# A change to a kernel

A Trainium2 kernel in raw Bass. Each change is traced through the code before it is run; then its result is given, and at the end why.

## The inputs

From the reference program:

~~~python
kernel_name = 'mk_conv_seq_d4_conv_nhwc384_r4_cfc780'
~~~

The reference program's inputs, by name, type and shape:

~~~text
x: float32 [16, 56, 56, 96]
L0_conv_mask_matrix: float32 [1024, 1, 49, 49]
L0_conv_norm1_scale: float32 [96]
L0_conv_norm1_bias: float32 [96]
L0_conv_qkv_w: float32 [96, 288]
L0_conv_qkv_b: float32 [288]
L0_conv_rel_bias_table: float32 [169, 12]
L0_conv_proj_w: float32 [96, 96]
L0_conv_proj_b: float32 [96]
L0_conv_norm2_scale: float32 [96]
L0_conv_norm2_bias: float32 [96]
L0_conv_mlp_w1: float32 [96, 384]
L0_conv_mlp_b1: float32 [384]
L0_conv_mlp_w2: float32 [384, 96]
L0_conv_mlp_b2: float32 [96]
L1_conv_norm1_w: float32 [96]
L1_conv_norm1_b: float32 [96]
L1_conv_qkv_w: float32 [96, 288]
L1_conv_qkv_b: float32 [288]
L1_conv_rel_bias_table: float32 [169, 12]
L1_conv_proj_w: float32 [96, 96]
L1_conv_proj_b: float32 [96]
L1_conv_norm2_w: float32 [96]
L1_conv_norm2_b: float32 [96]
L1_conv_mlp_w1: float32 [96, 384]
L1_conv_mlp_b1: float32 [384]
L1_conv_mlp_w2: float32 [384, 96]
L1_conv_mlp_b2: float32 [96]
L2_conv_norm1_w: float32 [96]
L2_conv_norm1_b: float32 [96]
L2_conv_qkv_w: float32 [288, 96]
L2_conv_qkv_b: float32 [288]
L2_conv_rel_bias_table: float32 [169, 12]
L2_conv_proj_w: float32 [96, 96]
L2_conv_proj_b: float32 [96]
L2_conv_norm2_w: float32 [96]
L2_conv_norm2_b: float32 [96]
L2_conv_fc1_w: float32 [384, 96]
L2_conv_fc1_b: float32 [384]
L2_conv_fc2_w: float32 [96, 384]
L2_conv_fc2_b: float32 [96]
L3_conv_ln1_g: float32 [96]
L3_conv_ln1_b: float32 [96]
L3_conv_qkv_w: float32 [96, 288]
L3_conv_qkv_b: float32 [288]
L3_conv_proj_w: float32 [96, 96]
L3_conv_proj_b: float32 [96]
L3_conv_rpb_table: float32 [169, 4]
L3_conv_ln2_g: float32 [96]
L3_conv_ln2_b: float32 [96]
L3_conv_fc1_w: float32 [96, 384]
L3_conv_fc1_b: float32 [384]
L3_conv_ln3_g: float32 [384]
L3_conv_ln3_b: float32 [384]
L3_conv_fc2_w: float32 [384, 96]
L3_conv_fc2_b: float32 [96]
~~~

## The kernel

This version passes the check below. Parts that the changes do not touch are left out, as marked.

~~~python
import numpy as np
import concourse.bass as bass
from concourse import mybir
from contextlib import ExitStack
F32 = mybir.dt.float32
ALU = mybir.AluOpType
ACT = mybir.ActivationFunctionType
AX = mybir.AxisListType
B, H, W, C = 16, 56, 56, 96
WS, SHIFT = 7, 3
N = WS * WS
NWR = H // WS
PAIRS_IMG = NWR * NWR // 2
ROW2 = 64
IMGS = 4
GROUPS = B // IMGS
NP = IMGS * PAIRS_IMG
QUAD = 4
NQ = NP // QUAD
HID = 4 * C
HC = HID // 128
LAYERS = 4
EPS = 1e-5
HEADS = [12, 12, 12, 4]
KEYROW = 4 * N
TABLE = 2 * WS - 1
P = 128
# ... lines 28 to 42 left out
class Unit:
    def __init__(self, index, count, offset=0):
        self.base, self.count, self.offset = index, count, offset
        self.static = isinstance(index, int)
    def __add__(self, d):
        return Unit(self.base, self.count, self.offset + d)
    def __sub__(self, d):
        return self + -d
    @property
    def index(self):
        return self.base + self.offset
    @property
    def done(self):
        return self.count + self.offset + 1
def constants():
# ... lines 58 to 62 left out
    half = (np.arange(2 * N) // N)[:, None]
# ... lines 64 to 83 left out
def build(nc, d, x_in, out):
    ctx = ExitStack()
    with ctx:
        def sb(name, shape):
            return ctx.enter_context(nc.sbuf_tensor(name, shape, F32))
        def sem(name):
            return ctx.enter_context(nc.semaphore(name))
        x = sb("x", [P, 2 * NP, C])
        mask0 = sb("mask0", [P, NP, N])
        mv = sb("mv", [P, NP, 2])
# ... lines 94 to 97 left out
        bst = sb("bst", [P, 2, QUAD, 6])
        agg = sb("agg", [P, 2, QUAD, 2])
# ... lines 100 to 112 left out
        gb = sb("gb", [C, LAYERS, 4])
        gb3 = sb("gb3", [P, 2, HC])
        bias = [sb(f"bias{l}", [P, 1 if l == 0 else 4, HEADS[l] * N]) for l in range(LAYERS)]
        hT = sb("hT", [C + 1, 2, 2, 2, N])
        QT = sb("QT", [P, 2, 3, 2, ROW2])
# ... lines 118 to 120 left out
        OT = sb("OT", [C + 1, 2, P])
# ... lines 122 to 124 left out
        h4 = sb("h4", [C + 1, 2, QUAD, P])
        G = sb("G", [P, 2, HC, QUAD * P])
# ... lines 127 to 132 left out
        def lend(of, rows, shape):
            flat, at = room[of]
            size = int(np.prod(shape))
            room[of][1] += size
            assert room[of][1] <= flat.shape[1]
            keys = "abcd"[:len(shape)]
            return flat[0:rows, at:at + size].rearrange(
                f"p ({' '.join(keys)}) -> p {' '.join(keys)}", **dict(zip(keys, shape)))
        S = lend("gl", P, [2, 12 * N])
        E = lend("gl", P, [2, 12 * N])
        Ot = lend("G", P, [2, C])
        xn = lend("G", P, [2, C])
        PT = lend("G", 2 * N, [2, 6, 2, N])
        Kbd = lend("G", P, [2, 2, 4, N])
        QT3 = lend("G", C, [2, 2, ROW2])
        room["G"][1] -= 2 * 2 * ROW2
        masked_bias = [lend("gl", P, [12, N]), lend("G", P, [12, N])]
        mask4 = G[:, 0, 0, 0:4 * N].rearrange("p (a b) -> p a b", a=4)
        ps = ctx.enter_context(nc.psum_tensor("ps", [P, 8, 512], F32))
        s_const = sem("const_loaded")
        s_braw = sem("bias_raw_loaded")
        s_braw0 = sem("first_bias_raw_loaded")
        s_bsec = sem("bias_raw_copied")
        s_tab = sem("bias_tables_ready")
        s_memset = sem("pads_set")
        s_x = sem("x_loaded")
        s_out = sem("x_stored")
        s_fin = sem("group_finished")
        a_xn, a_t1, a_ht, a_qkv, a_q, a_k, a_v, a_sc = (sem(n) for n in (
            "xn_ready", "xnT_done", "hT_ready", "qkv_done", "q_ready", "k_ready", "v_ready", "scores_done"))
        a_mb, a_bi, a_mx, a_sub, a_exp, a_pta, a_ptb, a_pte, a_pv = (sem(n) for n in (
            "bias_masked", "biased", "max_ready", "sub_ready", "exp_ready", "PT_first_done", "PT_second_done", "PT_ready", "pv_done"))
        a_rec, a_o, a_ot, a_ote, a_y, a_res = (sem(n) for n in (
            "recip_ready", "o_ready", "OT_done", "OT_ready", "y_done", "residual_done"))
        s_ones = sem("output_pads_set")
        s_stand = sem("waits_held")
        (x_bn, x_agg, x_mv), (a_bn, a_agg, a_mv), (m_bn, m_agg, m_mv) = (
            [sem(f"{when}_{what}") for what in ("bn_stats_done", "bn_aggr_done", "mean_var_kept")]
            for when in ("load", "attention", "mlp"))
        s_chain = sem("norm_chain")
        s_nm = sem("norm_mean_ready")
        s_avg = sem("average_done")
        s_pow = sem("image_rstd_ready")
        s_ve = sem("token_var_eps_ready")
        s_rstd = sem("token_rstd_ready")
        m_xn, m_c2, m_t, m_h, m_w1, m_g, m_w2, m_res = (sem(n) for n in (
            "mlp_xn_ready", "mlp_bias_added", "mlp_xnT_done", "mlp_hT_ready", "mlp_w1_done",
            "mlp_gelu_ready", "mlp_w2_done", "mlp_residual_done"))
        l_w1, l_g, l_bn, l_mv, l_vp, l_pow, l_n, l_t, l_e = (sem(n) for n in (
            "ln3_w1_done", "ln3_gelu_ready", "ln3_bn_done", "ln3_mean_var", "ln3_var_eps", "ln3_rstd",
            "ln3_normed", "ln3_T_done", "ln3_T_ready"))
        block = ctx.enter_context(nc.Block())
        Sps = ps[:, 0:3, 0:KEYROW]
        PTps = ps[0:2 * N, 3:5, 0:6 * N].rearrange("p b (j w q) -> p b j w q", j=3, w=2)
        Kps = ps[0:C, 5, 0:2 * N].rearrange("p (w n) -> p w n", w=2)
        Vps = ps[0:2 * N, 5, 2 * N:2 * N + 2 * C].rearrange("p (w n) -> p w n", w=2)
        T1ps = ps[0:C, 6, 0:P]
        OTps = ps[0:C, 6, P:2 * P]
        Qps = ps[0:C, 6, 2 * P:2 * P + 2 * N].rearrange("p (w n) -> p w n", w=2)
        Yps = ps[:, 7, 256:256 + C]
        LAYER_WAITS = LAYERS * NP
        RSTD_PHASES = 2 * LAYERS - 2
        def steps(eng, total, base, body, skew, unroll, full):
            for i in range(-skew, full):
                body(Unit(0, base, i), i, lambda d: 0 <= i + d < total)
            with eng.Fori(full, total - skew - unroll + 1, unroll) as r:
                n = eng.snap(base + r)
                nc.disable_value_cache = False
                for j in range(unroll):
                    body(Unit(r, n, j), j, lambda d: True)
                nc.disable_value_cache = True
            for i in range(total - skew, total + skew + 1):
                body(Unit(0, base, i), i, lambda d: 0 <= i + d < total)
        def pair_steps(eng, base, body):
            steps(eng, NP, base, body, 4, 4, 8)
        def quad_steps(eng, base, body):
            steps(eng, NQ, base, body, 2, 2, 4)
        def outputs_of(nh):
            width = 2 * (C // nh) + 2
            return ps[:, 7, 0:width * nh // 2].rearrange("p (b n) -> p b n", n=width)
        def min_unit(i, top):
            return i - (i.index - top) if i.static and i.index > top else i
        def stand(eng):
            eng.sem_inc(s_stand, 1)
        def waits(eng):
            def wait(s, p):
                if not (p.static and p.index < 0):
                    eng.wait_ge(s, p.done)
            return wait
        def runs():
            A = NWR
            for r in range(WS):
# ... lines 225 to 229 left out
                for a, row in rows:
                    for w in range(2):
                        for j in range(4):
# ... lines 233 to 236 left out
                            if w:
                                yield slice(q + cut, q + WS), a, j, row, (col + cut) % W
        def tokens(sp, g, store, s):
            dram = out if store else x_in
            rows_of = x[:, bass.ds((g % 2) * NP, NP), :].rearrange("p (a j) c -> p a j c", j=4)
            n = 0
            for q, a, j, row, col in runs():
                step = a.step or 1
                count = len(range(a.start, a.stop, step))
                far = bass.AP(dram.tensor, g * (IMGS * H * W * C) + (row * W + col) * C,
                              [[C, q.stop - q.start], [step * WS * W * C, count], [1, C]])
                near = rows_of[q, a, j, :]
                dst, src = (far, near) if store else (near, far)
                sp.dma_start(dst, src).then_inc(s, 16)
                n += 1
            return n
        def masks(sp, g):
            for m in range(IMGS):
                for w in range(2):
                    src = bass.AP(d["L0_conv_mask_matrix"].tensor,
                                  (g * IMGS + m) * (2 * PAIRS_IMG * N * N) + w * N * N,
                                  [[N, N], [2 * N * N, PAIRS_IMG], [1, N]])
                    sp.dma_start(mask0[ROW2 * w:ROW2 * w + N, m * PAIRS_IMG:(m + 1) * PAIRS_IMG, :],
                                 src).then_inc(s_x, 16)
        TOK_DMAS = len(list(runs()))
        LOADS = TOK_DMAS + 2 * IMGS
        n_const = [0]
        def stage(l):
            flat = gl[:, :, :, :].rearrange("p a b c -> p (a b c)")
            return flat[:, 12 * N * l:12 * N * l + HEADS[l] * N]
        def load_bias(eng, l, loaded):
            nh = HEADS[l]
            for r in range(WS):
                staged = stage(l)[WS * r:WS * (r + 1), :].rearrange("p (h a b) -> p h a b", h=nh, a=WS)
                for rk in range(WS):
                    src = bass.AP(d[names(l)["table"]].tensor, (r + rk) * TABLE,
                                  [[1, WS], [TABLE * TABLE, nh], [1, WS]])
                    eng.dma_start(staged[:, :, rk, :], src).then_inc(loaded, 16)
        @block.sync
        def _(sp):
            def load(dst, src):
                sp.dma_start(dst, src).then_inc(s_const, 16)
                n_const[0] += 16
            nc.disable_value_cache = True
            load(ident[:, :], d["ident"])
            load(kmask[:, :, :].rearrange("p a b -> p (a b)"), d["kmask"])
            load(vmask[:, :], d["vmask"])
            load(choose[:, :], d["choose"])
            load(vones[:, :], d["vones"])
            load(average[:, :], d["average"])
            for l in range(LAYERS):
                k = names(l)
                def row(name):
                    return d[k[name]].rearrange("(a n) -> a n", a=1)
                def col(name):
                    return d[k[name]].rearrange("(n a) -> n a", a=1)
                load(wqkv[0:C, l, :], d[k["wqkv"]])
                load(wqkv[C:C + 1, l, :], row("bqkv"))
                load(wp[0:C, l, :], d[k["wp"]])
                load(wp[C:C + 1, l, :], row("bp"))
                load(w1[0:C, l, :], d[k["w1"]])
                load(w1[C:C + 1, l, :], row("c1"))
                load(w2[:, l, :, :], d[k["w2"]].rearrange("(c p) n -> p c n", p=P))
                load(c2[:, l, :], row("c2").to_broadcast([P, C]))
                for j, n in enumerate(("g1", "b1", "g2", "b2")):
                    load(gb[:, l, j:j + 1], col(n))
            for j, n in enumerate(("L3_conv_ln3_g", "L3_conv_ln3_b")):
                for c in range(HC):
                    load(gb3[:, j, c:c + 1], d[n][P * c:P * (c + 1)].rearrange("(n a) -> n a", a=1))
            sp.wait_ge(s_memset, 2)
            tokens(sp, 0, False, s_x)
            masks(sp, 0)
            load(mask4[:, :, :].rearrange("p a b -> p (a b)"), d["mask4"])
            with sp.Fori(1, GROUPS) as g:
                sp.wait_ge(s_out, (g - 1) * (16 * TOK_DMAS))
                stand(sp)
                sp.wait_ge(s_x, g * (16 * LOADS))
                stand(sp)
                tokens(sp, g, False, s_x)
                sp.wait_ge(a_res, (g - 1) * LAYER_WAITS + NP)
                stand(sp)
                masks(sp, g)
                sp.wait_ge(s_fin, g)
                stand(sp)
                tokens(sp, g - 1, True, s_out)
            sp.wait_ge(s_fin, GROUPS)
            tokens(sp, GROUPS - 1, True, s_out)
            sp.wait_ge(s_out, GROUPS * (16 * TOK_DMAS))
            stand(sp)
        @block.gpsimd
        def _(pool):
            for t in (mask0, QT, G, gl):
                pool.memset(t[:], 0.0)
            for t in (hT, OT, h4):
                pool.memset(t[:], 1.0)
            for l in range(LAYERS):
                pool.memset(bias[l][:], 0.0)
            pool.memset(eps[:], EPS)
            pool.memset(neghalf[:], -0.5).then_inc(s_memset, 1)
# ... lines 336 to 342 left out
            with pool.Fori(0, GROUPS) as g:
                xb = pool.snap((g % 2) * NP, min_val=0, max_val=NP)
                for l in range(LAYERS):
                    base = pool.snap(g * LAYER_WAITS + l * NP)
                    mbase = pool.snap(g * (LAYERS * NQ) + l * NQ)
                    def norm(k):
                        if l == 0:
                            pool.wait_ge(s_nm, g * 2 + k + 1)
                            pool.tensor_tensor(rstd[:, 0:IMGS], vpe[:, 0:IMGS], neghalf[:, 0:IMGS],
                                               ALU.pow).then_inc(s_pow, 1)
                    def token_rstd(first, phase):
                        count = (g * RSTD_PHASES + phase) * NQ
                        count = count + first.index // QUAD if first.static else pool.snap(count + first.index // QUAD)
                        four = bass.ds(first.index, QUAD)
                        pool.tensor_tensor(rstd[:, four], mv[:, four, 1], eps[:, :], ALU.add).then_inc(s_ve, 1)
                        pool.wait_ge(s_ve, count + 1)
                        stand(pool)
                        pool.tensor_tensor(rstd[:, four], rstd[:, four], neghalf[:, :], ALU.pow).then_inc(s_rstd, 1)
# ... lines 361 to 379 left out
                    norm(1)
                    mwait = waits(pool)
                    def mlp(i, j0, on):
                        s = j0 % 2
                        if on(1):
                            p = i + 1
                            mwait(m_xn, p)
                            v = x[:, bass.ds(xb + p.index * QUAD, QUAD), :]
                            b = c2[:, l, :].unsqueeze(1).to_broadcast([P, QUAD, C])
                            pool.tensor_tensor(v, v, b, ALU.add).then_inc(m_c2, 1)
                        if l < LAYERS - 1 and on(-2):
                            mwait(m_mv, i - 2)
                            token_rstd(Unit((i - 2).index * QUAD, None), 2 * l)
                        if l == LAYERS - 1 and on(0):
                            pool.wait_ge(l_vp, g * NQ + i.index + 1)
                            pool.tensor_tensor(r3[:, s, :], vp3[:, s, :], neghalf[:, 0:QUAD],
                                               ALU.pow).then_inc(l_pow, 1)
                    quad_steps(pool, mbase, mlp)
        @block.scalar
        def _(act):
            act.wait_ge(s_memset, 2)
            load_bias(act, 0, s_braw0)
            act.wait_ge(s_const, n_const[0])
            with act.Fori(0, GROUPS) as g:
                for l in range(LAYERS):
                    base = act.snap(g * LAYER_WAITS + l * NP)
                    mbase = act.snap(g * (LAYERS * NQ) + l * NQ)
                    wait = waits(act)
                    nh = HEADS[l]
                    blocks = nh // 2
                    def attend(i, j, on):
                        t, o = j % 2, (j + 1) % 2
                        if on(-1):
                            wait(a_sub, i - 1)
                            act.activation(E[:, o, 0:nh * N], S[:, o, 0:nh * N], ACT.Exp).then_inc(a_exp, 1)
                        if on(1):
                            wait(a_qkv, i + 1)
# ... lines 417 to 433 left out
                        if on(-3):
                            if not on(2):
                                wait(a_ot, i - 3)
                            act.activation(OT[0:C, o, :], OTps, ACT.Copy).then_inc(a_ote, 1)
                        if on(2):
                            act.activation(
                                hT[0:C, t, :, :, :],
                                T1ps.rearrange("p (w q) -> p w q", w=2)[:, :, 0:N].unsqueeze(2)
                                .to_broadcast([C, 2, 2, N]),
                                ACT.Identity, bias=gb[:, l, 1:2], scale=gb[:, l, 0:1]).then_inc(a_ht, 1)
                        if on(-1) and blocks > 3:
                            wait(a_ptb, i - 1)
                            act.activation(PT[:, o, 3:6, :, :], PTps[:, 1, :, :, :], ACT.Copy).then_inc(a_pte, 1)
                    pair_steps(act, base, attend)
                    mwait = waits(act)
                    lbase = g * NQ
                    def mlp(i, j0, on):
                        s = j0 % 2
                        if on(1):
                            p, t = i + 1, (s + 1) % 2
                            mwait(m_t, p)
                            mwait(m_w1, p - 2)
                            act.activation(h4[0:C, t, :, :].rearrange("p a b -> p (a b)"),
                                           ps[0:C, t, :], ACT.Identity,
                                           bias=gb[:, l, 3:4], scale=gb[:, l, 2:3]).then_inc(m_h, 1)
                        if on(0):
                            mwait(m_w1, i)
                            mwait(m_w2, i - 2)
                            func = ACT.Gelu_apprx_tanh if l == 0 else ACT.Gelu
                            act.activation(
                                G[:, s, :, :].rearrange("p c (k q) -> p c k q", q=ROW2)[:, :, :, 0:N],
                                ps[:, 2:2 + HC, 0:2 * QUAD * N].rearrange("p c (k q) -> p c k q", q=N),
                                func).then_inc(m_g, 1)
                    def mlp3(i, j0, on):
                        s = j0 % 2
                        if on(1):
                            p, t = i + 1, (s + 1) % 2
                            mwait(m_t, p)
                            mwait(m_w1, p - 2)
                            act.activation(h4[0:C, t, :, :].rearrange("p a b -> p (a b)"),
                                           ps[0:C, 0, :], ACT.Identity,
                                           bias=gb[:, l, 3:4], scale=gb[:, l, 2:3]).then_inc(m_h, 1)
                            for j in range(QUAD):
                                act.wait_ge(l_w1, (lbase + p.index) * QUAD + j + 1)
                                if j == 0 and not (p.static and p.index < 2):
                                    act.wait_ge(l_t, lbase + p.index - 1)
                                act.activation(gl[:, t, j, :], ps[:, 1 + j % 2, 0:HID],
                                               ACT.Gelu).then_inc(l_g, 1)
                        if on(0):
                            act.wait_ge(l_t, lbase + i.index + 1)
                            mwait(m_w2, i - 2)
                            for c in range(HC):
                                last = act.activation(G[:, s, c, :], ps[:, 3 + c, :], ACT.Identity,
                                                      bias=gb3[:, 1, c:c + 1], scale=gb3[:, 0, c:c + 1])
                            last.then_inc(m_g, 1)
                    quad_steps(act, mbase, mlp3 if l == LAYERS - 1 else mlp)
        @block.tensor
        def _(pe):
            pe.wait_ge(s_const, n_const[0])
            with pe.Fori(0, GROUPS) as g:
                for l in range(LAYERS):
                    base = pe.snap(g * LAYER_WAITS + l * NP)
                    mbase = pe.snap(g * (LAYERS * NQ) + l * NQ)
                    wait = waits(pe)
                    nh = HEADS[l]
                    blocks = nh // 2
                    Ops = outputs_of(nh)
                    def norm0(k):
                        for n in range(2):
                            pe.wait_ge(s_avg, g * 8 + 4 * k + 2 * n + 1)
                            pe.matmul(ps[:, 7, 0:IMGS], average[:, :], isum[:, :],
                                      start=True, stop=True).then_inc(s_avg, 1)
                    if l == 0:
                        norm0(0)
                    def attend(i, j, on):
                        t, o = j % 2, (j + 1) % 2
                        def transposed(b):
                            return pe.matmul(
                                PTps[:, b // 3, b % 3, :, :].rearrange("p w q -> p (w q)"),
                                E[:, o, 2 * N * b:2 * N * (b + 1)], choose[:, :], start=True, stop=True)
                        def scores(k):
                            for w in range(2):
                                q = QT[:, t, k, w, :] if nh == 12 else QT3[0:C, t, w, :]
                                last = pe.matmul(Sps[ROW2 * w:ROW2 * (w + 1), k, :], q,
                                                 Kbd[0:P if nh == 12 else C, t, w, :, :].rearrange("p a b -> p (a b)"),
                                                 start=True, stop=True)
                            return last
# ... lines 521 to 545 left out
                        if on(-3):
                            wait(a_o, i - 3)
                            wait(a_q, min_unit(i + 1, NP - 1))
                            pe.transpose(OTps, Ot[:, o, :], ident[:, :]).then_inc(a_ot, 1)
                        if on(2):
# ... lines 551 to 572 left out
                    if l == 0:
                        norm0(1)
                    mwait = waits(pe)
                    lbase = g * NQ
                    def second(p, t):
                        mwait(m_g, p)
                        mwait(m_res, p - 2)
                        for j in range(QUAD):
                            for c in range(HC):
                                last = pe.matmul(ps[:, 6 + t, C * j:C * (j + 1)],
                                                 G[:, t, c, P * j:P * (j + 1)], w2[:, l, c, :],
                                                 start=(c == 0), stop=(c == HC - 1))
                        last.then_inc(m_w2, 1)
                    def first(p, t, bank):
                        mwait(m_xn, p)
                        for j in range(QUAD):
                            last = pe.transpose(ps[0:C, bank, P * j:P * (j + 1)], xn4[:, t, j, :], ident[:, :])
                        last.then_inc(m_t, 1)
                    def mlp(i, j0, on):
                        s = j0 % 2
                        o = (s + 1) % 2
                        if on(1):
                            mwait(m_h, i - 1)
                            first(i + 1, o, o)
                        if on(0):
                            mwait(m_h, i)
                            mwait(m_g, i - 1)
                            for c in range(HC):
                                last = pe.matmul(
                                    ps[:, 2 + c, 0:2 * QUAD * N].rearrange("p (k q) -> p k q", q=N),
                                    w1[:, l, P * c:P * (c + 1)],
                                    h4[:, s, :, :].rearrange("p a (w q) -> p (a w) q", q=ROW2)[:, :, 0:N],
                                    start=True, stop=True)
                            last.then_inc(m_w1, 1)
                        if on(-1):
                            second(i - 1, o)
                    def mlp3(i, j0, on):
                        s = j0 % 2
                        o = (s + 1) % 2
                        if on(1):
                            p = i + 1
                            mwait(m_h, p - 1)
                            first(p, o, 0)
                            mwait(m_h, p)
                            for j in range(QUAD):
                                k = (lbase + p.index) * QUAD + j
                                if not (p.static and p.index * QUAD + j < 2):
                                    pe.wait_ge(l_g, k - 1)
                                last = pe.matmul(ps[:, 1 + j % 2, 0:HID], h4[:, o, j, :], w1[:, l, :],
                                                 start=True, stop=True).then_inc(l_w1, 1)
                            pe.wait_ge(l_w1, (lbase + p.index + 1) * QUAD)
                            pe.sem_inc(m_w1, 1)
                        if on(0):
                            pe.wait_ge(l_n, lbase + i.index + 1)
                            mwait(m_g, i - 1)
                            for j in range(QUAD):
                                for c in range(HC):
                                    last = pe.transpose(ps[:, 3 + c, P * j:P * (j + 1)],
                                                        gl[:, s, j, P * c:P * (c + 1)], ident[:, :])
                            last.then_inc(l_t, 1)
                        if on(-1):
                            second(i - 1, o)
                    quad_steps(pe, mbase, mlp3 if l == LAYERS - 1 else mlp)
        @block.vector
        def _(dve):
            dve.memset(x[:], 0.0).then_inc(s_memset, 1)
            dve.wait_ge(s_memset, 2)
            dve.wait_ge(s_const, n_const[0])
            for t in range(4):
                dve.tensor_copy(Vbd[:, t, :, :, 16:18].rearrange("p a b n -> p (a b) n"),
                                vones[:, :].unsqueeze(1).to_broadcast([2 * N, 12, 2]))
            dve.wait_ge(s_braw, 16 * (LAYERS - 1) * WS * WS)
            dve.wait_ge(s_braw0, 16 * WS * WS)
            dve.wait_ge(s_bsec, 16 * LAYERS)
            for l in range(LAYERS):
                nh = HEADS[l]
                for v in range(1 if l == 0 else 4):
                    for w in range(2):
                        r = slice(ROW2 * w, ROW2 * w + N)
                        dst = bias[l][r, v, :].rearrange("p (h k) -> p h k", k=N)
                        src = stage(l)[r, :].rearrange("p (h k) -> p h k", k=N)[:, :, ::-1]
                        if l == 0:
                            last = dve.tensor_copy(dst, src)
                        else:
                            last = dve.tensor_tensor(dst, src, mask4[r, v, :].unsqueeze(1).to_broadcast([N, nh, N]),
                                                     ALU.add)
                last.then_inc(s_tab, 1)
            dve.wait_ge(s_tab, LAYERS)
            with dve.Fori(0, GROUPS) as g:
                xb = dve.snap((g % 2) * NP, min_val=0, max_val=NP)
                dve.wait_ge(s_x, (g + 1) * (16 * LOADS))
                stand(dve)
                def stats(u, at, n, t, bn):
                    stand(dve)
                    for j in range(n):
                        last = dve.bn_stats(bst[:, t, j, :], x[:, xb + (at + j), :])
                    last.then_inc(bn, 1)
                def aggregate(u, n, t, bn, ag):
                    dve.wait_ge(bn, u.done)
                    stand(dve)
                    for j in range(n):
                        last = dve.bn_aggr(agg[:, t, j, :], bst[:, t, j, :])
                    last.then_inc(ag, 1)
                def keep(u, at, n, t, ag, kept):
                    dve.wait_ge(ag, u.done)
                    dve.tensor_copy(mv[:, bass.ds(at, n), :], agg[:, t, 0:n, :]).then_inc(kept, 1)
                def all_stats(u, at, n, t, bn, ag, kept):
                    stats(u, at, n, t, bn)
                    aggregate(u, n, t, bn, ag)
                    keep(u, at, n, t, ag, kept)
                def load_stats(i, j, on):
                    if on(0):
                        stats(i, i.index * QUAD, QUAD, j % 2, x_bn)
                    if on(-1):
                        aggregate(i - 1, QUAD, (j + 1) % 2, x_bn, x_agg)
                        keep(i - 1, (i - 1).index * QUAD, QUAD, (j + 1) % 2, x_agg, x_mv)
                steps(dve, NQ, g * NQ, load_stats, 2, 2, 2)
                for l in range(LAYERS):
                    base = dve.snap(g * LAYER_WAITS + l * NP)
                    mbase = dve.snap(g * (LAYERS * NQ) + l * NQ)
                    wait = waits(dve)
                    nh = HEADS[l]
                    kind = 0 if nh == 12 else 1
                    blocks = nh // 2
                    n = nh * N
                    dh = C // nh
                    def norm(k):
                        if l > 0:
                            dve.wait_ge(s_rstd, (g * RSTD_PHASES + 2 * l - 1 + k) * NQ)
                            stand(dve)
                            return
                        if k:
                            dve.wait_ge(a_mv, base + NP)
                        else:
                            dve.wait_ge(x_mv, (g + 1) * NQ)
                        done = g * 2 + k
                        chain = g * 8 + 4 * k
                        means = mv[:, :, 0].rearrange("p (i a) -> p i a", i=IMGS)
                        dev = vpe[:, :].rearrange("p (i a) -> p i a", i=IMGS)
                        imb = imean[:, :].unsqueeze(2).to_broadcast([P, IMGS, PAIRS_IMG])
                        ch = g * 12 + 6 * k
                        dve.reduce_sum(isum[:, :], means, axis=AX.X).then_inc(s_avg, 1)
                        dve.wait_ge(s_avg, chain + 2)
                        dve.tensor_copy(imean[:, :], ps[:, 7, 0:IMGS]).then_inc(s_chain, 1)
                        dve.wait_ge(s_chain, ch + 1)
                        dve.tensor_tensor(dev, means, imb, ALU.subtract).then_inc(s_chain, 1)
                        dve.wait_ge(s_chain, ch + 2)
                        dve.tensor_tensor(vpe[:, :], vpe[:, :], vpe[:, :], ALU.mult).then_inc(s_chain, 1)
                        dve.wait_ge(s_chain, ch + 3)
                        dve.tensor_tensor(vpe[:, :], vpe[:, :], mv[:, :, 1], ALU.add).then_inc(s_chain, 1)
                        dve.wait_ge(s_chain, ch + 4)
                        dve.reduce_sum(isum[:, :], dev, axis=AX.X).then_inc(s_avg, 1)
                        dve.wait_ge(s_avg, chain + 4)
                        dve.tensor_scalar(vpe[:, 0:IMGS], ps[:, 7, 0:IMGS], EPS, None, ALU.add).then_inc(s_nm, 1)
                        dve.tensor_copy(means, imb).then_inc(s_chain, 1)
                        dve.wait_ge(s_pow, done + 1)
                        dve.tensor_copy(dev, rstd[:, 0:IMGS].unsqueeze(2).to_broadcast([P, IMGS, PAIRS_IMG])
                                        ).then_inc(s_chain, 1)
# ... lines 731 to 733 left out
                    def normed(dst, p):
                        return dve.tensor_scalar(dst, x[:, xb + p, :], mv[:, p, 0:1], scale[:, bass.ds(p, 1)],
                                                 ALU.subtract, ALU.mult)
                    norm(0)
                    Ops = outputs_of(nh)
                    if nh == 4:
                        dve.tensor_copy(Vbd3[:, :, :, :, 48:50].rearrange("p s t w n -> p (s t w) n"),
                                        vones[:, :].unsqueeze(1).to_broadcast([2 * N, 16, 2]))
                    dve.memset(ps[:, 7, 0:256], 1.0).then_inc(s_ones, 1)
                    dve.wait_ge(s_ones, g * LAYERS + l + 1)
                    low = [None]
                    def attend(i, j, on):
# ... lines 746 to 749 left out
                        if on(-4):
                            wait(a_y, r)
                            dve.tensor_tensor(x[:, xb + r.index, :], Yps, x[:, xb + r.index, :], ALU.add).then_inc(a_res, 1)
                        if l > 0 and on(0) and j % 4 == 0:
                            low[0] = 2 * (((i.index // 4) % NWR + 1) // NWR)
                            if not i.static:
                                low[0] = dve.snap(low[0], min_val=0, max_val=2)
                        if on(0):
                            if l == 0:
                                b = masked_bias[t].rearrange("p h k -> p (h k)")
                                dve.wait_ge(a_mb, g * NP + i.index + 1)
                                if not i.static:
                                    stand(dve)
                            else:
                                b = bias[l][:, bass.ds(low[0], 2), :][:, (j % 4) // 3, :]
                            dst, scores = S[:, t, 0:n], Sps[:, 0, :]
                            if nh == 12:
                                b, dst, scores = (b.rearrange("p (g n) -> p g n", g=3),
                                                  dst.rearrange("p (g n) -> p g n", g=3), Sps)
                            wait(a_sc, i)
                            dve.tensor_tensor(dst, scores, b, ALU.add).then_inc(a_bi, 1)
                        if on(-4):
                            wait(a_res, r)
                            stats(r, r.index, 1, t, a_bn)
                        if on(-3):
                            wait(a_pv, i - 3)
                            dve.reciprocal(rec[:, 0:nh].rearrange("p (t a) -> p t a", a=2),
                                           Ops[:, :, 2 * dh:2 * dh + 2]).then_inc(a_rec, 1)
                        if on(-4):
                            aggregate(r, 1, t, a_bn, a_agg)
                        if on(-3):
                            wait(a_rec, i - 3)
                            dve.tensor_tensor(
                                Ot[:, o, :].rearrange("p (t a n) -> p t a n", t=blocks, a=2),
                                Ops[:, :, 0:2 * dh].rearrange("p t (a n) -> p t a n", a=2),
                                rec[:, 0:nh].rearrange("p (t a) -> p t a", a=2).unsqueeze(3)
# ... lines 786 to 790 left out
                        if on(1):
                            wait(a_qkv, i + 1)
                            dve.tensor_tensor(
                                Kbd[0:C, o, :, :, :], Kps.unsqueeze(2).to_broadcast([C, 2, 4, N]),
                                kmask[:, kind, :].unsqueeze(1).unsqueeze(3).to_broadcast([C, 2, 4, N]),
                                ALU.mult).then_inc(a_k, 1)
                            vb, vm = (Vbd, vmask[:, 0:16]) if nh == 12 else (Vbd3, vmask[:, 16:64])
                            dve.tensor_tensor(
                                vb[:, u, :, :, 0:2 * dh].rearrange("p t w n -> p w t n"),
                                Vps.rearrange("p w (t n) -> p w t n", t=blocks),
                                vm.unsqueeze(1).unsqueeze(1).to_broadcast([2 * N, 2, blocks, 2 * dh]),
                                ALU.mult).then_inc(a_v, 1)
                        if on(-4):
                            keep(r, r.index, 1, t, a_agg, a_mv)
                    pair_steps(dve, base, attend)
                    norm(1)
                    mwait = waits(dve)
                    lbase = dve.snap(g * NQ)
                    last_layer = l == LAYERS - 1
                    def mlp(i, j0, on):
                        s = j0 % 2
                        o = (s + 1) % 2
                        if last_layer and on(0):
                            dve.wait_ge(l_pow, lbase + i.index + 1)
                            for j in range(QUAD):
                                last = dve.tensor_scalar(gl[:, s, j, :], gl[:, s, j, :], mv3[:, s, j, 0:1],
                                                         r3[:, s, j:j + 1], ALU.subtract, ALU.mult)
                            last.then_inc(l_n, 1)
                        if on(2):
                            p = i + 2
                            mwait(m_t, p - 2)
                            for j in range(QUAD):
                                last = normed(xn4[:, s, j, :], p.index * QUAD + j)
                            last.then_inc(m_xn, 1)
                        if last_layer and on(1):
                            p = i + 1
                            for j in range(QUAD):
                                dve.wait_ge(l_g, (lbase + p.index) * QUAD + j + 1)
                                last = dve.bn_stats(bst[:, o, j, :], gl[:, o, j, :])
                            last.then_inc(l_bn, 1)
                            dve.wait_ge(l_bn, lbase + p.index + 1)
                            stand(dve)
                            for j in range(QUAD):
                                last = dve.bn_aggr(mv3[:, o, j, :], bst[:, o, j, :])
                            last.then_inc(l_mv, 1)
                            dve.wait_ge(l_mv, lbase + p.index + 1)
                            dve.tensor_scalar(vp3[:, o, :], mv3[:, o, :, 1], EPS, None, ALU.add).then_inc(l_vp, 1)
                        if on(-1):
                            p = i - 1
                            mwait(m_w2, p)
                            mwait(m_c2, p)
                            v = x[:, bass.ds(xb + p.index * QUAD, QUAD), :]
                            dve.tensor_tensor(v, ps[:, 6 + o, 0:QUAD * C].rearrange("p (a c) -> p a c", c=C), v,
                                              ALU.add).then_inc(m_res, 1)
                            if not last_layer:
                                mwait(m_res, p)
                                all_stats(p, p.index * QUAD, QUAD, o, m_bn, m_agg, m_mv)
                    quad_steps(dve, mbase, mlp)
                dve.wait_ge(m_res, (g + 1) * (LAYERS * NQ))
                for s in (m_bn, m_agg, m_mv):
                    dve.sem_inc(s, NQ)
                dve.sem_inc(s_fin, 1)
_CONST = constants()
def kernel(**inputs):
    import concourse.bacc as _bacc
    from concourse.bass_utils import run_bass_kernel_spmd as _run
    nc = _bacc.Bacc("TRN2", target_bir_lowering=False, num_devices=1)
    arrays, d = {}, {}
    def give(name, a):
        a = np.ascontiguousarray(a)
        arrays[name + "_dram"] = a
        d[name] = nc.dram_tensor(name + "_dram", a.shape, mybir.dt.from_np(a.dtype), kind="ExternalInput").ap()
# ... lines 863 to 872 left out
    out = nc.dram_tensor("out_0_dram", (B, H, W, C), F32, kind="ExternalOutput").ap()
# ... lines 874 to 877 left out
~~~

## The check

Each version is built for the chip and then run in the instruction-level simulator with its race detector on. The run must end, and the outputs must be finite and agree with the reference within bounds. A version can fail by a data race, a semaphore race, a deadlock, NaN or inf, wrong values, a read of memory that it has not written, or a refusal by the build. The simulator fills memory that was never written with NaN and refuses most reads of bytes that still belong to an earlier tile. The race detector takes semaphore waits and drains, with what follows from them, as order. Queue order serves between TensorE's matmuls and transposes, except in the row-tile case below; on another engine it does not order a compute instruction's write after an earlier compute instruction's read, whatever the distance. It also counts as data races, when nothing orders them, two engines on one PSUM bank and 32-partition quadrant, reads included; two matmuls from different row tiles of one tiling mode into one bank and quadrant; and two Pool instructions in which different Q7 cores both read or both write the same 16 partitions, the cores being counted from each operand's start partition. A wait on an engine's compute instruction covers its earlier compute instructions. Most reads of SBUF or PSUM bytes last written under another tensor's name are refused, padding included.

## Change 1, to the kernel above

~~~diff
--- before.py
+++ after.py
@@ -156,6 +156,7 @@
         s_tab = sem("bias_tables_ready")
         s_memset = sem("pads_set")
         s_x = sem("x_loaded")
+        s_next = sem("next_group_loaded")
         s_out = sem("x_stored")
         s_fin = sem("group_finished")
         a_xn, a_t1, a_ht, a_qkv, a_q, a_k, a_v, a_sc = (sem(n) for n in (
@@ -308,17 +309,18 @@
             masks(sp, 0)
             load(mask4[:, :, :].rearrange("p a b -> p (a b)"), d["mask4"])
             with sp.Fori(1, GROUPS) as g:
-                sp.wait_ge(s_out, (g - 1) * (16 * TOK_DMAS))
-                stand(sp)
-                sp.wait_ge(s_x, g * (16 * LOADS))
-                stand(sp)
                 tokens(sp, g, False, s_x)
                 sp.wait_ge(a_res, (g - 1) * LAYER_WAITS + NP)
                 stand(sp)
                 masks(sp, g)
+                sp.wait_ge(s_x, (g + 1) * (16 * LOADS))
+                sp.sem_inc(s_next, 1)
                 sp.wait_ge(s_fin, g)
                 stand(sp)
                 tokens(sp, g - 1, True, s_out)
+                sp.wait_ge(s_out, g * (16 * TOK_DMAS))
+                stand(sp)
+            sp.sem_inc(s_next, 1)
             sp.wait_ge(s_fin, GROUPS)
             tokens(sp, GROUPS - 1, True, s_out)
             sp.wait_ge(s_out, GROUPS * (16 * TOK_DMAS))
@@ -468,11 +470,6 @@
                         s = j0 % 2
                         if on(1):
                             p, t = i + 1, (s + 1) % 2
-                            mwait(m_t, p)
-                            mwait(m_w1, p - 2)
-                            act.activation(h4[0:C, t, :, :].rearrange("p a b -> p (a b)"),
-                                           ps[0:C, 0, :], ACT.Identity,
-                                           bias=gb[:, l, 3:4], scale=gb[:, l, 2:3]).then_inc(m_h, 1)
                             for j in range(QUAD):
                                 act.wait_ge(l_w1, (lbase + p.index) * QUAD + j + 1)
                                 if j == 0 and not (p.static and p.index < 2):
@@ -486,6 +483,13 @@
                                 last = act.activation(G[:, s, c, :], ps[:, 3 + c, :], ACT.Identity,
                                                       bias=gb3[:, 1, c:c + 1], scale=gb3[:, 0, c:c + 1])
                             last.then_inc(m_g, 1)
+                        if on(2):
+                            p = i + 2
+                            mwait(m_t, p)
+                            mwait(m_w1, p - 2)
+                            act.activation(h4[0:C, s, :, :].rearrange("p a b -> p (a b)"),
+                                           ps[0:C, 0, :], ACT.Identity,
+                                           bias=gb[:, l, 3:4], scale=gb[:, l, 2:3]).then_inc(m_h, 1)
                     quad_steps(act, mbase, mlp3 if l == LAYERS - 1 else mlp)
         @block.tensor
         def _(pe):
@@ -611,8 +615,6 @@
                         o = (s + 1) % 2
                         if on(1):
                             p = i + 1
-                            mwait(m_h, p - 1)
-                            first(p, o, 0)
                             mwait(m_h, p)
                             for j in range(QUAD):
                                 k = (lbase + p.index) * QUAD + j
@@ -630,6 +632,9 @@
                                     last = pe.transpose(ps[:, 3 + c, P * j:P * (j + 1)],
                                                         gl[:, s, j, P * c:P * (c + 1)], ident[:, :])
                             last.then_inc(l_t, 1)
+                        if on(2):
+                            mwait(m_h, i + 1)
+                            first(i + 2, s, 0)
                         if on(-1):
                             second(i - 1, o)
                     quad_steps(pe, mbase, mlp3 if l == LAYERS - 1 else mlp)
@@ -658,35 +663,35 @@
                                                      ALU.add)
                 last.then_inc(s_tab, 1)
             dve.wait_ge(s_tab, LAYERS)
+            def stats(u, half, at, n, t, bn):
+                stand(dve)
+                for j in range(n):
+                    last = dve.bn_stats(bst[:, t, j, :], x[:, half + (at + j), :])
+                last.then_inc(bn, 1)
+            def aggregate(u, n, t, bn, ag):
+                dve.wait_ge(bn, u.done)
+                stand(dve)
+                for j in range(n):
+                    last = dve.bn_aggr(agg[:, t, j, :], bst[:, t, j, :])
+                last.then_inc(ag, 1)
+            def keep(u, at, n, t, ag, kept):
+                dve.wait_ge(ag, u.done)
+                dve.tensor_copy(mv[:, bass.ds(at, n), :], agg[:, t, 0:n, :]).then_inc(kept, 1)
+            def all_stats(u, half, at, n, t, bn, ag, kept):
+                stats(u, half, at, n, t, bn)
+                aggregate(u, n, t, bn, ag)
+                keep(u, at, n, t, ag, kept)
+            dve.wait_ge(s_x, 16 * LOADS)
+            def load_stats(i, j, on):
+                if on(0):
+                    stats(i, 0, i.index * QUAD, QUAD, j % 2, x_bn)
+                if on(-1):
+                    aggregate(i - 1, QUAD, (j + 1) % 2, x_bn, x_agg)
+                    keep(i - 1, (i - 1).index * QUAD, QUAD, (j + 1) % 2, x_agg, x_mv)
+            steps(dve, NQ, 0, load_stats, 2, 2, 2)
             with dve.Fori(0, GROUPS) as g:
                 xb = dve.snap((g % 2) * NP, min_val=0, max_val=NP)
-                dve.wait_ge(s_x, (g + 1) * (16 * LOADS))
-                stand(dve)
-                def stats(u, at, n, t, bn):
-                    stand(dve)
-                    for j in range(n):
-                        last = dve.bn_stats(bst[:, t, j, :], x[:, xb + (at + j), :])
-                    last.then_inc(bn, 1)
-                def aggregate(u, n, t, bn, ag):
-                    dve.wait_ge(bn, u.done)
-                    stand(dve)
-                    for j in range(n):
-                        last = dve.bn_aggr(agg[:, t, j, :], bst[:, t, j, :])
-                    last.then_inc(ag, 1)
-                def keep(u, at, n, t, ag, kept):
-                    dve.wait_ge(ag, u.done)
-                    dve.tensor_copy(mv[:, bass.ds(at, n), :], agg[:, t, 0:n, :]).then_inc(kept, 1)
-                def all_stats(u, at, n, t, bn, ag, kept):
-                    stats(u, at, n, t, bn)
-                    aggregate(u, n, t, bn, ag)
-                    keep(u, at, n, t, ag, kept)
-                def load_stats(i, j, on):
-                    if on(0):
-                        stats(i, i.index * QUAD, QUAD, j % 2, x_bn)
-                    if on(-1):
-                        aggregate(i - 1, QUAD, (j + 1) % 2, x_bn, x_agg)
-                        keep(i - 1, (i - 1).index * QUAD, QUAD, (j + 1) % 2, x_agg, x_mv)
-                steps(dve, NQ, g * NQ, load_stats, 2, 2, 2)
+                next_xb = dve.snap(((g + 1) % 2) * NP, min_val=0, max_val=NP)
                 for l in range(LAYERS):
                     base = dve.snap(g * LAYER_WAITS + l * NP)
                     mbase = dve.snap(g * (LAYERS * NQ) + l * NQ)
@@ -770,7 +775,7 @@
                             dve.tensor_tensor(dst, scores, b, ALU.add).then_inc(a_bi, 1)
                         if on(-4):
                             wait(a_res, r)
-                            stats(r, r.index, 1, t, a_bn)
+                            stats(r, xb, r.index, 1, t, a_bn)
                         if on(-3):
                             wait(a_pv, i - 3)
                             dve.reciprocal(rec[:, 0:nh].rearrange("p (t a) -> p t a", a=2),
@@ -807,6 +812,10 @@
                     mwait = waits(dve)
                     lbase = dve.snap(g * NQ)
                     last_layer = l == LAYERS - 1
+                    if last_layer:
+                        dve.wait_ge(s_next, g + 1)
+                        stand(dve)
+                    next_count = dve.snap((g + 1) * NQ)
                     def mlp(i, j0, on):
                         s = j0 % 2
                         o = (s + 1) % 2
@@ -835,6 +844,10 @@
                             last.then_inc(l_mv, 1)
                             dve.wait_ge(l_mv, lbase + p.index + 1)
                             dve.tensor_scalar(vp3[:, o, :], mv3[:, o, :, 1], EPS, None, ALU.add).then_inc(l_vp, 1)
+                        if last_layer and on(0):
+                            u = Unit(0, next_count, i.index) if i.static else Unit(
+                                i.base, dve.snap(next_count + i.base), i.offset)
+                            all_stats(u, next_xb, i.index * QUAD, QUAD, s, x_bn, x_agg, x_mv)
                         if on(-1):
                             p = i - 1
                             mwait(m_w2, p)
@@ -844,7 +857,7 @@
                                               ALU.add).then_inc(m_res, 1)
                             if not last_layer:
                                 mwait(m_res, p)
-                                all_stats(p, p.index * QUAD, QUAD, o, m_bn, m_agg, m_mv)
+                                all_stats(p, xb, p.index * QUAD, QUAD, o, m_bn, m_agg, m_mv)
                     quad_steps(dve, mbase, mlp)
                 dve.wait_ge(m_res, (g + 1) * (LAYERS * NQ))
                 for s in (m_bn, m_agg, m_mv):
~~~

### Trace

1. Diff, in order.
 - New semaphore `s_next`.
 - Sync loop: the waits on `s_out` and `s_x` at the top go. A wait `s_x >= (g + 1) * (16 * LOADS)` and `sem_inc(s_next, 1)` follow `masks(sp, g)`. A wait on `s_out` closes the trip. One more `sem_inc(s_next, 1)` follows the loop.
 - Scalar `mlp3`: the h4 activation (bank 0 to `h4`) moves from `on(1)` to a later `on(2)` block, slot `s`.
 - Tensor `mlp3`: `first` into bank 0 moves to `on(2)`, after the bank 3.. transposes.
 - Vector: the helpers leave the group loop and take `half`. Group 0's stats run once before the loop, behind `s_x >= 16 * LOADS`. The per-group `s_x` wait goes. `next_xb` and `next_count` appear. The last layer waits for `s_next`, and its mlp runs `all_stats` on the next half into `bst`, `agg`, `mv`. Other callers gain `xb`.

2. Sizes: NP = 4·24 or 4·32? `PAIRS_IMG = NWR * NWR // 2` with NWR = 8 gives 32, so NP = 128 and NQ = 32. GROUPS = 4, and the sync loop has trips g = 1, 2, 3.

3. `s_next` count. The trips give 1, 2, 3, and the increment after the loop gives 4. Vector waits for g + 1 = 1, 2, 3, 4. Sync trip g needs `a_res` of group g-1's layer 0 and, from the trip before, `s_fin >= g - 1`. Both come before the Vector wait in group g-1's last layer. The fourth increment needs `s_fin >= 3` and group 2's store, both available before group 3's last mlp must proceed. No cycle here.

4. Is x's half free when a trip loads it? Trip 2 writes half 0. Trip 1 ended with `sp.wait_ge(s_out, g * (16 * TOK_DMAS))`, so group 0's store has read it. Trip 3 is the same with half 1. The bytes are safe against the stores.

5. The removed wait on `s_x`: what did it hold? Before the change, trip 1 had `sp.wait_ge(s_x, 1 * (16 * LOADS))` before `tokens(sp, 1, False, s_x)`. Group 1's increments could therefore not begin before all of group 0's had arrived. In the new code the sync queue runs `tokens(sp, 0, False, s_x)`, `masks(sp, 0)`, the `mask4` load, and then trip 1's first instruction is `tokens(sp, g, False, s_x)`. Is there any other wait between them? The only sync wait ahead is `sp.wait_ge(s_memset, 2)`, which stands before group 0's own loads. The relocated `s_x` wait in trip 1 is for 2·16·LOADS and stands after group 1's tokens and masks.

6. Who waits for group 0? Vector: `dve.wait_ge(s_x, 16 * LOADS)` and then `bn_stats` on `x[:, 0 + ...]`. LOADS = TOK_DMAS + 8. In flight on `s_x` are LOADS DMAs of group 0 and TOK_DMAS of group 1. Could group 1's increments fill the count? The Trainium skill's DMA page says completion is not FIFO per issuing engine, and that two DMAs in flight sharing one semaphore let a later one's early engine completions fill the count. For example, with one mask or token DMA of group 0 still 16 short, one token DMA of group 1 brings the value to 16·LOADS. The wait passes with some of group 0's rows not landed. Nothing closes this, so the wait can be met by different increments.

7. Do later trips have the same fault? Trip 2's tokens come after trip 1's `s_x >= 2·16·LOADS`, and trip 3's after 3·16·LOADS. Those waits are on exact totals. Only the group 0 to group 1 passage is open. The group 1 masks also wait for `a_res >= NP`, which is far later. The fault therefore lies in the TOK_DMAS token DMAs of trip 1, at the very start of the run.

8. Next-group stats into `mv`. At mlp step i, `keep` writes quads 4i..4i+3, while `normed` at the same step reads quad i+2. Quad i was read at step i-2. `keep` waits for `x_agg` on a `bn_aggr` issued later, which covers those reads. At i = 0, quad 0 was read at i = -2. At i = 31, quad 31 was read at 29. Pool's reads of `mv` end before `norm(1)`, which waits for `s_rstd >= (6g + 6)·NQ` in layer 3. Closed.

9. `bst` slots. At step i, ln3 uses slot o and the new stats slot s. Slot s was last read by ln3's `bn_aggr` at step i-1, covered by `dve.wait_ge(l_mv, ...)`. Slot o was last read by the new aggregate at step i-1, covered by `keep`'s wait on `x_agg`. `agg[s]` was read by `keep` at i-2, and the `x_bn` wait at i-1 covers that.

10. Counts. In group g, `x_bn` waits are (g+1)·32 + i + 1, after 32 from the initial run and 32 from each earlier group. Group 1's `norm(0)` waits for `x_mv >= 64`, which group 0's last layer supplies. In group 3, `next_xb` = 0 reads group 2's old, written half while nothing writes it. Harmless.

11. `mlp3` order. At i = -2 Tensor runs `first(0)`, with `m_h` of -1 skipped. Scalar waits `m_t` 0 and increments `m_h`. At i = -1 Tensor waits `m_h` 0, multiplies, then runs `first(1)`. At middle i, `first(i+2)` waits for `m_h` i+1, so bank 0 has been read, and for `m_xn` i+2, which Vector issues before its `l_g` waits of step i. `h4[s]` is rewritten after `m_w1` i. At i = 30 and 31 the `on(2)` blocks are off. Slots and order hold, with no deadlock.

12. Mask reads by Pool are partly left out. Vector's `s_nm` still follows `s_x` or `s_next`, so the printed chain carries the order for groups 1 to 3.

13. Weighing. The one fault is the first `s_x` wait on Vector, which trip 1's token DMAs can also satisfy because the guard on sync was removed. It is met at the start of the run and stands on every schedule as an ambiguous wait. The stale read of x that it permits is its consequence and the second candidate. The forecast is a report of a semaphore race on `s_x`.

Verdict before the run: it fails with a semaphore race (chance of passing: 5 in 100).

### Result

The version failed with a semaphore race.

~~~text
SemaphoreRace: DVE (I-22169) waits for semaphore $106 x_loaded >= 3776, which can be met by SP (I-113) (incremented it to 16), SP (I-114) (incremented it to 32), SP (I-115) (incremented it to 48), SP (I-116) (incremented it to 64), SP (I-117) (incremented it to 80), SP (I-118) (incremented it to 96), SP (I-119) (incremented it to 112), SP (I-120) (incremented it to 128), SP (I-121) (incremented it to 144), SP (I-122) (incremented it to 160), SP (I-123) (incremented it to 176), SP (I-124) (incremented it to 192), SP (I-125) (incremented it to 208), SP (I-126) (incremented it to 224), SP (I-127) (incremented it to 240), SP (I-128) (incremented it to 256), SP (I-129) (incremented it to 272), SP (I-130) (incremented it to 288), SP (I-131) (incremented it to 304), SP (I-132) (incremented it to 320), SP (I-133) (incremented it to 336), SP (I-134) (incremented it to 352), SP (I-135) (incremente
~~~

## Trying a fix

Steps 5 to 7 already found this fault. The message, cut at its end, names the wait on `x_loaded >= 3776`, which is 16 times LOADS of 236; trip 1's `tokens(sp, g, False, s_x)` can fill it. The sync queue has to hold group 0's full count before the loop; later trips already do.

~~~diff
--- before.py
+++ after.py
@@ -309,4 +309,6 @@
             masks(sp, 0)
             load(mask4[:, :, :].rearrange("p a b -> p (a b)"), d["mask4"])
+            sp.wait_ge(s_x, 16 * LOADS)
+            stand(sp)
             with sp.Fori(1, GROUPS) as g:
                 tokens(sp, g, False, s_x)
~~~

Group 1's first increment of `s_x` now follows the arrival of all 236 loads of group 0, so only those can meet Vector's wait for 3776. Trips 2 and 3 stay behind the exact totals. The new wait depends only on loads already issued, so it brings no cycle. The remaining risk is a fault that the report hid, in the moved `mlp3` blocks, the next-group statistics or a left-out line; the recounted slots and counts make it small. Chance of passing: 87 in 100.

The patched version passed the check.

The pass confirms that holding the sync queue at group 0's total removes the race, and that the moved `mlp3` blocks and the next-group statistics hide no fault that the check finds; the patched version was not run on a chip. The patch cures the fault. The sync queue does not have to wait for group 0's total itself, as the text before the run says: issuing group 1's loads after Vector's wait for 3776 would also meet the rule (not run). The patch gives up only the overlap of group 1's token loads with group 0's loads. The added `stand(sp)` was not tested alone.

## Why change 1 failed

The deciding rule, from the message, is that a wait must not be one that different increments can meet. On a shared DMA semaphore, an increment that the wait does not count is safe only when it is ordered after the wait, or after the increments that the wait counted. Before the change, trip 1's `sp.wait_ge(s_x, g * (16 * LOADS))` gave the second order. A chip would be exposed too: `bn_stats` could read rows of `x` that have not landed (not run).

The trace in hindsight. Steps 5 and 6 decided it: the only earlier sync wait is on `s_memset`, and one group 1 DMA can supply the missing 16. Step 8 has one false detail: at mlp step i, `keep` writes quad i, which is the pairs 4i..4i+3, and not quads 4i..4i+3. Its conclusion holds, since the rest of the step reasons about quad i. Step 12 leans on left-out Pool lines for the mask reads. The failure and the pass of the patched version settle steps 5 to 7. The pass also shows that the check accepts the moved `on(2)` blocks, the shared `bst`, `agg` and `mv` slots and the `s_next` count, as steps 3 and 8 to 11 argued. It settles nothing about the chip.

To carry over. When a wait on a shared DMA semaphore is moved past the issue of the next batch, check each wait on the earlier batches' total: every increment of the next batch must still be ordered after that wait, or after all the increments that it counts, the passage from the prologue into the first trip included.
